# A change to a kernel

A Trainium2 kernel in Tile for eight cores. Each change is traced through the code before it is run; then its result is given, and at the end why.

## The inputs

From the reference program:

~~~python
kernel_name = 'mk_xattn_ffn_d1_seqx_r4_42dba7'
~~~

The reference program's inputs, by name, type and shape, before any split over the cores:

~~~text
x: bfloat16 [4, 512, 512]
ctx_2048: bfloat16 [4, 512, 512]
L0_xattn_q_w: bfloat16 [512, 2048]
L0_xattn_q_b: bfloat16 [2048]
L0_xattn_k_w: bfloat16 [512, 2048]
L0_xattn_k_b: bfloat16 [2048]
L0_xattn_v_w: bfloat16 [512, 2048]
L0_xattn_v_b: bfloat16 [2048]
L0_xattn_ki_w: bfloat16 [512, 2048]
L0_xattn_ki_b: bfloat16 [2048]
L0_xattn_vi_w: bfloat16 [512, 2048]
L0_xattn_vi_b: bfloat16 [2048]
L0_xattn_o_w: bfloat16 [2048, 512]
L0_xattn_o_b: bfloat16 [512]
L0_xattn_nq_s: bfloat16 [2048]
L0_xattn_nkt_s: bfloat16 [2048]
L0_xattn_nki_s: bfloat16 [2048]
L0_ffn_w1: bfloat16 [1408, 512]
L0_ffn_w2: bfloat16 [512, 1408]
L0_ffn_w3: bfloat16 [1408, 512]
~~~

## The kernel

This version passes the check below.

~~~python
import math
from contextlib import ExitStack
import concourse.bass as bass
import concourse.tile as tile
from concourse import mybir
from concourse.libnrt import (
    PhysicalAddress,
    get_dma_mask_from_physical,
    logical_to_physical_core_id,
)
BF = mybir.dt.bfloat16
F32 = mybir.dt.float32
ALU = mybir.AluOpType
ACT = mybir.ActivationFunctionType
AX = mybir.AxisListType
ET = mybir.EngineType
P = 128
NH = 8
MAGIC = 12582912.0
SAFE = 76.0
GROUP = [list(range(8))]
def input_shard_spec():
    pair = ("core_a", "core_b")
    every = ("core_a", "core_b", "hbm")
    spec = {
        "x": (pair, None, None),
        "ctx_2048": (pair, None, None),
        "L0_xattn_o_w": ("hbm", None),
        "L0_ffn_w1": (every, None),
        "L0_ffn_w3": (every, None),
        "L0_ffn_w2": (every, None),
    }
    for n in ("q", "k", "v", "ki", "vi"):
        spec[f"L0_xattn_{n}_w"] = (None, "hbm")
        spec[f"L0_xattn_{n}_b"] = ("hbm",)
    for n in ("nq_s", "nkt_s", "nki_s"):
        spec[f"L0_xattn_{n}"] = ("hbm",)
    return spec
def _target(arm, rank):
    base = arm.logical - arm.logical % 8
    phys = logical_to_physical_core_id(base + rank, arm.node_id_4)
    pa = PhysicalAddress.from_phys(phys, node_id=arm.node_id_4)
    return pa, get_dma_mask_from_physical(int(arm) % 128, phys)
def kernel(tc, ins, outs):
    nc = tc.nc
    with ExitStack() as es:
        _body(tc, nc, ins, outs[0], es)
def _body(tc, nc, ins, out, es):
    x = ins["x"]
    ctx = ins["ctx_2048"]
    W = {n: ins[f"L0_xattn_{n}_w"] for n in ("q", "k", "v", "ki", "vi", "o")}
    w1, w2, w3 = ins["L0_ffn_w1"], ins["L0_ffn_w2"], ins["L0_ffn_w3"]
    hh = nc.sync.partition_id() & 1
    cp = es.enter_context(tc.sbuf_pool(name="const", bufs=1))
    wp = es.enter_context(tc.sbuf_pool(name="work", bufs=2))
    absr = cp.tile([1, 8, 4], F32, name="absr")
    wall = cp.tile([P, 8, 2112], BF, name="wall")
    ssr = cp.tile([P, 8], F32, name="ssr")
    colr = cp.tile([P, 4], F32, name="colr")
    por = [cp.tile([P, 512], F32, name=f"por{i}") for i in range(2)]
    fin = [cp.tile([P, 7, 256], BF, name=f"fin{i}") for i in range(4)]
    es.enter_context(tc.manual_schedule(engines={ET.PE, ET.Activation, ET.DVE, ET.Pool}))
    ones = cp.tile([P, P], BF, name="ones")
    nc.vector.memset(ones[:], 1.0)
    zeros = cp.tile([P, 64], BF, name="zeros")
    nc.vector.memset(zeros[:], 0.0)
    ident = cp.tile([P, P], BF, name="ident")
    nc.gpsimd.memset(ident[:], 0.0)
    nc.gpsimd.affine_select(
        out=ident[:], in_=ident[:], compare_op=ALU.not_equal, fill=1.0,
        base=0, pattern=[[-1, P]], channel_multiplier=1)
    onesf = cp.tile([P, P], F32, name="onesf")
    nc.vector.memset(onesf[:], 1.0)
    epsb = cp.tile([P, 4], F32, name="epsb")
    nc.vector.memset(epsb[:, 0:1], 1e-5)
    nc.vector.memset(epsb[:, 1:2], 2048 * 1e-6)
    nc.vector.memset(epsb[:, 2:3], math.log(2048.0 / math.sqrt(128.0)))
    nc.vector.memset(epsb[:, 3:4], -MAGIC)
    mhalf = cp.tile([P, 1], F32, name="mhalf")
    nc.vector.memset(mhalf[:], -0.5)
    ind = cp.tile([P, 4, 2], BF, name="ind")
    nc.vector.memset(ind[:, 0:2, 0:1], 1.0)
    nc.vector.memset(ind[:, 0:2, 1:2], 0.0)
    nc.vector.memset(ind[:, 2:4, 0:1], 0.0)
    nc.vector.memset(ind[:, 2:4, 1:2], 1.0)
    nc.vector.memset(ind[0:1, 2, 0:1], 1.0)
    nc.vector.memset(ind[0:1, 2, 1:2], 0.0)
    for f in fin[:3]:
        nc.vector.memset(f[:], 0.0)
    nc.scalar.preload_act_table_set("natural_log_exp_and_others")
    vec = cp.tile([64, P], BF, name="vec")
    for i, n in ((2, "ki_b"), (5, "nq_s"), (7, "nki_s"), (1, "k_b"), (6, "nkt_s"),
                 (0, "q_b"), (3, "v_b"), (4, "vi_b")):
        (nc.scalar if i in (2, 5, 7, 1) else nc.gpsimd).dma_start(
            out=vec[8 * i:8 * i + 8, :],
            in_=ins[f"L0_xattn_{n}"].rearrange("(h p) -> h p", p=P))
    cx = cp.tile([P, 4, 512], BF, name="cx", tag="cx")
    for i in range(2):
        nc.sync.dma_start(
            out=cx[:, 2 * i:2 * i + 2, :],
            in_=ctx[0, i * 256:(i + 1) * 256].rearrange("(t p) d -> p t d", p=P))
    wt = {}
    def loadw(n, a, b):
        if n not in wt:
            wt[n] = cp.tile([P, 4, 1024], BF, name=f"w{n}", tag=f"w{n}")
        nc.sync.dma_start(out=wt[n][:, :, a:b], in_=W[n].rearrange("(c p) n -> p c n", p=P)[:, :, a:b])
    xs = cp.tile([P, 4, 512], BF, name="xs")
    for i, off in ((0, hh * 256), (1, 256 - hh * 256)):
        nc.sync.dma_start(
            out=xs[:].rearrange("p (t s) d -> p s t d", s=2)[:, i],
            in_=x[0, bass.ds(off, 256), :].rearrange("(t p) d -> p t d", p=P))
    for a, b in ((0, 256), (256, 512), (512, 1024)):
        loadw("ki", a, b)
        loadw("k", a, b)
    loadw("q", 0, 512)
    loadw("q", 512, 1024)
    n1 = cp.tile([P, 2, 512], BF, name="n1")
    n3 = cp.tile([P, 2, 512], BF, name="n3")
    n2 = cp.tile([64, 1408], BF, name="n2")
    nc.sync.dma_start(out=n1[:, 0, :], in_=w1[0:128, :])
    nc.sync.dma_start(out=n1[0:48, 1, :], in_=w1[128:176, :])
    nc.sync.dma_start(out=n3[:, 0, :], in_=w3[0:128, :])
    nc.sync.dma_start(out=n3[0:48, 1, :], in_=w3[128:176, :])
    nc.sync.dma_start(out=n2[:], in_=w2[:, :])
    for n in ("vi", "v"):
        loadw(n, 0, 512)
        loadw(n, 512, 1024)
    ow = cp.tile([P, NH, 512], BF, name="ow")
    nc.sync.dma_start(out=ow[:], in_=W["o"].rearrange("(h p) n -> p h n", p=P))
    ob = cp.tile([P, 512], BF, name="ob")
    nc.sync.dma_start(out=ob[:], in_=ins["L0_xattn_o_b"][:].partition_broadcast(P))
    kT = cp.tile([P, NH, 512], BF, name="kT", tag="kT")
    qT = cp.tile([P, NH, 512], BF, name="qT")
    aTA = cp.tile([P, NH, 256], BF, name="aTA")
    sso = cp.tile([P, 8], F32, name="sso")
    cT = cp.tile([P, 4, 512], BF, name="cT", tag="cT")
    xT = cp.tile([P, 4, 512], BF, name="xT", tag="xT")
    vA = cp.tile([P, 3, NH, 129], BF, name="vA")
    vM = cp.tile([P, NH, 258], BF, name="vM")
    mean = cp.tile([P, 4], F32, name="mean")
    mean127 = cp.tile([P, 4], F32, name="mean127")
    wr = cp.tile([P, 2112], BF, name="wr")
    wm = cp.tile([P, 2112], BF, name="wm")
    xb = cp.tile([P, 2, 512], F32, name="xb", tag="xn")
    nc.gpsimd.memset(fin[3][:], 0.0)
    nc.gpsimd.memset(vA[:, :, :, 128:129], 1.0)
    nc.gpsimd.memset(vM[:, :, 0:129], 0.0)
    nc.gpsimd.memset(vM[0:1, :, 128:129], 1.0)
    nc.gpsimd.memset(vM[:, :, 257:258], 1.0)
    nc.gpsimd.memset(vM[0:1, :, 257:258], 0.0)
    cc = es.enter_context(tc.collective(
        replica_groups=GROUP,
        shared_outs=[absr[:], wall[:], ssr[:], colr[:]] + [b[:] for b in por + fin],
        sems=10,
    ))
    s_abs, s_w, s_ss, s_col, s_p0, s_p1, *s_fin = cc.sems
    s_po = (s_p0, s_p1)
    def to_pair(buf_out, buf_in, sem):
        for arm in tc.SwitchCoreId([ET.Pool], n=128):
            pa, mask = _target(arm, (arm.logical % 8) ^ 1)
            cc.remote_dma(
                buf_out, buf_in, remote_sem=sem, pid=pa.pnc,
                routing_id=pa.rid, dma_engine_mask=mask,
            )
    def from_pair(buf_out, sem):
        cc.wait_inc(sem, 16, acquire=[buf_out])
    def to_rank0(i, buf_in):
        for arm in tc.SwitchCoreId([ET.Pool], n=128):
            me = arm.logical % 8
            if me:
                pa, mask = _target(arm, 0)
                cc.remote_dma(fin[i][:, me - 1, :], buf_in, remote_sem=s_fin[i], pid=pa.pnc,
                              routing_id=pa.rid, dma_engine_mask=mask)
            else:
                total = sum(
                    bin(get_dma_mask_from_physical(
                        logical_to_physical_core_id(arm.logical + r, arm.node_id_4),
                        int(arm) % 128)).count("1")
                    for r in range(1, 8))
                cc.wait_inc(s_fin[i], total, acquire=[fin[i][:]])
    def stats(src, dst):
        st = wp.tile([P, 6], F32, name="bst")
        nc.vector.bn_stats(st[:], src)
        nc.vector.bn_aggr(dst, st[:])
    with tc.psum_pool(name="ps1", bufs=1, reuse_waits="tile") as pp:
        def bank(name="mm"):
            return pp.tile([P, 512], F32, name=name, tag="mm", bufs=5)
        def tbank(shape, name):
            return pp.tile(shape, BF, name=name, tag="tp", bufs=2)
        def transpose_tokens(src, dst, t, pt, evac=None):
            for c in range(4):
                nc.tensor.transpose(pt[:, c, :], src[:, t, c * P:(c + 1) * P], ident[:])
            evac = evac or (nc.vector.tensor_copy if t % 2 else nc.scalar.copy)
            evac(dst[:, :, t * P:(t + 1) * P], pt[:])
        warm = pp.tile([P, P], F32, name="warm", tag="ss", bufs=1)
        def keep_warm(n):
            for i in range(n):
                nc.tensor.matmul(warm[:], ones[:], ones[:], start=True, stop=True)
        keep_warm(26)
        for t in range(4):
            transpose_tokens(cx, cT, t, pp.tile([P, 4, P], BF, name="ptc", tag="mm", bufs=5))
        keep_warm(14)
        pv = tbank([P, 64], "pv")
        nc.tensor.transpose(pv[:], vec[:], ident[0:64, 0:64])
        vecT = cp.tile([P, 8, 8], F32, name="vecT")
        nc.vector.tensor_copy(vecT[:].rearrange("p a b -> p (a b)"), pv[:])
        QB, KB, KIB = vecT[:, 0], vecT[:, 1], vecT[:, 2]
        vb = cp.tile([P, 8], F32, name="vb")
        bnd = cp.tile([P, 3], BF, name="bnd")
        sk = cp.tile([P, 3, 8], F32, name="sk")
        nc.vector.tensor_mul(sk[:, 0], vecT[:, 5], vecT[:, 7])
        nc.vector.tensor_mul(sk[:, 1], vecT[:, 5], vecT[:, 6])
        nc.vector.tensor_mul(sk[:, 2], sk[:, 1], vecT[:, 1])
        nc.vector.tensor_add(vb[:], vecT[:, 3], vecT[:, 4])
        nc.vector.tensor_reduce(bnd[:, 0:1], sk[:, 0:2].rearrange("p a b -> p (a b)"), AX.X, ALU.max,
                                apply_absolute_value=True)
        xn = cp.tile([P, 4, 512], BF, name="xn", tag="xn")
        mv1 = cp.tile([P, 4, 2], F32, name="mv1")
        rs1 = cp.tile([P, 4], F32, name="rs1")
        sqs = {}
        pss = pp.tile([P, 8, NH], F32, name="pss", tag="ss", bufs=1)
        nc.tensor.matmul(pss[:].rearrange("p t h -> p (t h)"), ones[:], zeros[:], start=True, stop=False, skip_group_check=True)
        def proj_k(h):
            ps = bank()
            hs = slice(h * P, (h + 1) * P)
            for c in range(4):
                nc.tensor.matmul(ps[:, 0:257], wt["ki"][:, c, hs], cT[:, c, 0:257],
                                 start=c == 0, stop=c == 3)
            for c in range(4):
                nc.tensor.matmul(ps[:, 257:512], wt["k"][:, c, hs], cT[:, c, 257:512],
                                 start=c == 0, stop=c == 3)
            sq = wp.tile([P, 512], BF, name="sq", bufs=5)
            nc.scalar.activation(sq[:, 0:257], ps[:, 0:257], ACT.Square, bias=KIB[:, h:h + 1])
            nc.scalar.activation(sq[:, 257:512], ps[:, 257:512], ACT.Square, bias=KB[:, h:h + 1])
            if h < 5:
                nc.scalar.activation(kT[:, h, 257:512], ps[:, 257:512], ACT.Identity,
                                     bias=sk[:, 2, h:h + 1], scale=sk[:, 1, h:h + 1])
            if h == 0:
                for t in range(4):
                    stats(xs[:, t, :], mv1[:, t, :])
            nc.vector.tensor_scalar(kT[:, h, 0:257], ps[:, 0:257], KIB[:, h:h + 1],
                                    sk[:, 0, h:h + 1], ALU.add, ALU.mult)
            if h >= 5:
                nc.vector.tensor_scalar(kT[:, h, 257:512], ps[:, 257:512], KB[:, h:h + 1],
                                        sk[:, 1, h:h + 1], ALU.add, ALU.mult)
            sqs[h] = sq
        def proj_q(h):
            ps = bank()
            hs = slice(h * P, (h + 1) * P)
            for c in range(4):
                nc.tensor.matmul(ps[:], wt["q"][:, c, hs], xT[:, c, :], start=c == 0, stop=c == 3)
            sq = wp.tile([P, 512], BF, name="sq", bufs=5)
            nc.scalar.activation(sq[:], ps[:], ACT.Square, bias=QB[:, h:h + 1])
            nc.vector.tensor_scalar(qT[:, h, :], ps[:], QB[:, h:h + 1], None, ALU.add)
            sqs[h] = sq
        def sumsq(h, o):
            for t in range(4):
                nc.tensor.matmul(pss[:, o + t, h:h + 1], sqs[h][:, t * P:(t + 1) * P], ones[:, 0:1],
                                 start=False, stop=h == NH - 1, skip_group_check=True)
        cen = cp.tile([P, 4, 512], BF, name="cen", tag="cx")
        cmb = cp.tile([P, 4, 3], BF, name="cmb")
        def token_means():
            pm = bank("pm")
            for c in range(4):
                for t in range(4):
                    nc.tensor.matmul(pm[:, 2 * c:2 * c + 2], cx[:, t, c * P:(c + 1) * P], ind[:, t, :],
                                     start=t == 0, stop=t == 3)
            pmv = pm[:, 0:8].rearrange("p (c k) -> p c k", k=2)
            nc.vector.tensor_scalar(cmb[:, :, 0], pmv[:, :, 0], 1.0 / 257, None, ALU.mult)
            nc.vector.tensor_scalar(cmb[:, :, 2], pmv[:, :, 1], 1.0 / 255, None, ALU.mult)
        def centre(c):
            for j, (a, b) in enumerate(((0, 257), (257, 512))):
                nc.vector.tensor_scalar(cen[:, c, a:b], cT[:, c, a:b], cmb[:, c, 2 * j:2 * j + 1],
                                        None, ALU.subtract)
        def weight_transpose(k):
            if k < 2:
                src = (n1, n3)[k]
                pt = tbank([P, 4, 176], "ptw")
                for c in range(4):
                    nc.tensor.transpose(pt[:, c, 0:128], src[:, 0, c * P:(c + 1) * P], ident[:])
                    nc.tensor.transpose(pt[:, c, 128:176], src[0:48, 1, c * P:(c + 1) * P], ident[0:48, 0:48])
            else:
                pt = tbank([P, 11, 64], "ptw2")
                for j in range(11):
                    nc.tensor.transpose(pt[:, j, :], n2[:, j * P:(j + 1) * P], ident[0:64, 0:64])
            nc.scalar.activation(wm[:, k * 704:(k + 1) * 704], pt[:].rearrange("p c f -> p (c f)"),
                                 ACT.Abs, accum_out=ab[:, k:k + 1])
            nc.vector.tensor_copy(wr[:, k * 704:(k + 1) * 704], pt[:].rearrange("p c f -> p (c f)"))
        ab = cp.tile([P, 4], F32, name="ab")
        abo = cp.tile([1, 4], F32, name="abo")
        nc.vector.memset(ab[:], 0.0)
        LAG = 3
        for h in range(NH):
            proj_k(h)
            if h >= LAG:
                sumsq(h - LAG, 0)
            if h == 1:
                token_means()
            if h == 1:
                nc.scalar.activation(rs1[:], mv1[:, :, 1], ACT.Ln, bias=epsb[:, 0:1])
                nc.scalar.activation(rs1[:], rs1[:], ACT.Exp, scale=-0.5)
                for t, eng in ((0, nc.vector), (2, nc.gpsimd), (1, nc.vector), (3, nc.gpsimd)):
                    eng.tensor_scalar(
                        xn[:, t, :], xs[:, t, :], mv1[:, t, 0:1], rs1[:, t:t + 1], ALU.subtract, ALU.mult)
            if h >= 4:
                transpose_tokens(xn, xT, h - 4, tbank([P, 4, P], "pt"))
        thr = cp.tile([P, 4], F32, name="thr")
        nthr = cp.tile([P, 4], F32, name="nthr")
        def share_mean():
            pab = bank("pab")
            nc.tensor.matmul(pab[:, 0:4], onesf[:], ab[:], start=True, stop=True)
            nc.vector.tensor_copy(abo[:], pab[0:1, 0:4])
            inc = cc.remote_dma_broadcast_einops(absr[:], abo[:], remote_sem=s_abs, repeat="R p f -> S p R f")
            cc.wait_inc(s_abs, inc, acquire=[absr[:]])
        def thresholds():
            pam = bank("pam")
            nc.tensor.matmul(pam[:, 0:32], onesf[0:1, :], absr[:].rearrange("p r f -> p (r f)"),
                             start=True, stop=True)
            nc.vector.tensor_reduce(mean[:], pam[:, 0:32].rearrange("p (r f) -> p f r", f=4), AX.X, ALU.add)
            nc.vector.tensor_scalar(mean[:], mean[:], 1.0 / (1408 * 512), 1e-5, ALU.mult, ALU.max)
            nc.vector.tensor_scalar(thr[:], mean[:], 0.5 * (1 + 2.0 ** -20), None, ALU.mult)
            nc.vector.tensor_scalar(nthr[:], mean[:], -0.5 * (1 + 2.0 ** -20), None, ALU.mult)
            nc.vector.tensor_scalar(mean127[:], mean[:], 0.5 / 127.0, None, ALU.mult)
        def ternary(k):
            ks = slice(k * 704, (k + 1) * 704)
            nc.scalar.activation(wm[:, ks], wr[:, ks], ACT.Sign, bias=nthr[:, k:k + 1])
            nc.scalar.activation(wr[:, ks], wr[:, ks], ACT.Sign, bias=thr[:, k:k + 1])
            nc.gpsimd.tensor_tensor(wm[:, ks], wm[:, ks], wr[:, ks], ALU.add)
        for h in range(NH):
            proj_q(h)
            if h == 0:
                for k in range(NH - LAG, NH):
                    sumsq(k, 0)
            if h >= LAG:
                sumsq(h - LAG, 4)
            if h in (1, 2, 3):
                weight_transpose(h - 1)
            if h == 6:
                share_mean()
            if 1 <= h < 5:
                centre(h - 1)
            if h == 5:
                nc.vector.tensor_copy(cmb[:, :, 1:2], cen[:, :, 256:257])
                nc.vector.memset(cen[:, :, 256:257], 0.0)
        pc = bank("pc")
        def const_values(n, a, b):
            o = 0 if n == "vi" else 16
            w = b - a
            for h in range(NH):
                hs = slice(h * P, (h + 1) * P)
                for c in range(4):
                    nc.tensor.matmul(pc[:, o + w * h:o + w * h + w], wt[n][:, c, hs], cmb[:, c, a:b],
                                     start=c == 0, stop=c == 3)
        def proj_v(t):
            n = "vi" if t < 2 else "v"
            dst = (vA[:, 0, :, 0:128], vA[:, 1, :, 0:128], vM[:, :, 129:257], vA[:, 2, :, 0:128])[t]
            for hf in range(2):
                ps = bank()
                for c in range(4):
                    nc.tensor.matmul(ps[:], cen[:, c, t * P:(t + 1) * P],
                                     wt[n][:, c, hf * 512:(hf + 1) * 512], start=c == 0, stop=c == 3)
                src = ps[:].rearrange("p (b d) -> p b d", d=P)
                (nc.scalar.copy if hf else nc.vector.tensor_copy)(dst[:, hf * 4:hf * 4 + 4], src)
        sumsq(NH - 3, 4)
        sumsq(NH - 2, 4)
        const_values("vi", 0, 2)
        sumsq(NH - 1, 4)
        own_ss = cp.tile([P, 8], F32, name="own_ss")
        hmax = cp.tile([P, 8], F32, name="hmax")
        nc.vector.tensor_reduce(own_ss[:], pss[:], AX.X, ALU.add)
        nc.vector.tensor_copy(sso[:, 0:4], own_ss[:, 0:4])
        nc.vector.tensor_copy(sso[:, 4:8:2], own_ss[:, 5:8:2])
        nc.vector.tensor_copy(sso[:, 5:8:2], own_ss[:, 4:8:2])
        to_pair(ssr[:], sso[:], s_ss)
        nc.vector.tensor_reduce(hmax[:], pss[:], AX.X, ALU.max)
        from_pair(ssr[:], s_ss)
        pcv = pc[:, 0:16].rearrange("p (h k) -> p h k", k=2)
        cv = cp.tile([P, 8], F32, name="cv")
        v256 = cp.tile([P, 8], BF, name="v256")
        nc.vector.tensor_copy(v256[:], pcv[:, :, 1])
        proj_v(0)
        for i in range(2):
            p8 = bank("p8")
            for h in range(4):
                nc.tensor.matmul(p8[0:1, h * P:(h + 1) * P], v256[:, 4 * i + h:4 * i + h + 1], ident[:],
                                 start=True, stop=True)
            nc.scalar.copy(vM[0:1, 4 * i:4 * i + 4, 0:128],
                           p8[0:1, :].rearrange("p (h d) -> p h d", d=P))
        const_values("v", 2, 3)
        rt = cp.tile([P, 8], F32, name="rt")
        rb = cp.tile([P, 2, 512], BF, name="rb")
        dg = cp.tile([P, 8, P], BF, name="dg")
        nc.vector.tensor_add(rt[:], ssr[:], own_ss[:])
        nc.scalar.activation(rt[:], rt[:], ACT.Ln, bias=epsb[:, 1:2])
        nc.scalar.activation(rt[:], rt[:], ACT.Exp, scale=-0.5)
        for t in range(8):
            nc.vector.tensor_scalar(dg[:, t, :], ident[:], rt[:, t:t + 1], None, ALU.mult)
        proj_v(1)
        thresholds()
        for i in range(2):
            pb = bank("pb")
            for t in range(4):
                nc.tensor.matmul(pb[:, t * P:(t + 1) * P], ones[:], dg[:, 4 * i + t, :], start=True, stop=True)
            nc.scalar.copy(rb[:, i, :], pb[:])
        def scale_qk(eng, h):
            eng.tensor_tensor(kT[:, h, :], kT[:, h, :], rb[:, 0, :], ALU.mult)
            eng.tensor_tensor(qT[:, h, :], qT[:, h, :], rb[:, 1, :], ALU.mult)
        for h in range(6, NH):
            scale_qk(nc.gpsimd, h)
        scale_qk(nc.vector, 0)
        ternary(0)
        proj_v(2)
        scale_qk(nc.vector, 1)
        ternary(1)
        proj_v(3)
        ternary(2)
        scale_qk(nc.vector, 2)
        nc.vector.tensor_add(cv[:], vb[:], pcv[:, :, 0])
        nc.vector.tensor_add(cv[:], cv[:], pc[:, 16:24])
        chl = cp.tile([P, 8, 2], BF, name="chl")
        nc.vector.tensor_copy(chl[:, :, 0], cv[:])
        nc.vector.tensor_sub(chl[:, :, 1], cv[:], chl[:, :, 0])
        for h in range(3, 6):
            scale_qk(nc.vector, h)
        nc.vector.tensor_mul(hmax[:], hmax[:], rt[:])
        nc.vector.tensor_mul(hmax[:], hmax[:], rt[:])
        nc.vector.tensor_reduce(bnd[:, 1:3], hmax[:].rearrange("p (a b) -> p a b", a=2), AX.X, ALU.max)
    escale = 2048.0 / math.sqrt(128.0)
    aTB = cp.tile([P, NH, 512], BF, name="aTB", tag="wvi")
    rec = cp.tile([P, NH, 4, 2], F32, name="rec")
    x2 = cp.tile([P, 2, 512], F32, name="x2", tag="cx")
    poo = cp.tile([P, 2, 512], F32, name="poo", tag="wki")
    xcs = cp.tile([P, 2, 512], F32, name="xcs", tag="xT")
    xqs = cp.tile([P, 2, 2, 512], BF, name="xqs", tag="cT")
    am = cp.tile([P, 2], F32, name="am")
    st4 = cp.tile([P, 2, 4], F32, name="st4")
    sqj = cp.tile([P, 512], BF, name="sqj")
    mx = cp.tile([P, 2], F32, name="mx")
    qsc = cp.tile([P, 2], F32, name="qsc")
    sc = cp.tile([P, 2, 2], F32, name="sc")
    def flip(pt, u, evac=nc.scalar.copy):
        h, half = u % NH, u // NH
        for qc in range(2):
            nc.tensor.transpose(pt[:, qc, :], ohs[u][:, qc, :], ident[:])
        dst = aTB[:, h, bass.ds(guard[0], 256)] if half else aTA[:, h, :]
        evac(dst, pt[:, 0:2].rearrange("p t q -> p (t q)"))
    def oproj(ps, s, heads=range(NH)):
        aT = (aTA, aTB)[s // 2]
        for h in heads:
            nc.tensor.matmul(ps, aT[:, h, (s % 2) * P:(s % 2 + 1) * P], ow[:, h, :],
                             start=h == 0, stop=h == NH - 1)
    def send_partial(t, ps):
        nc.scalar.copy(poo[:, t, :], ps)
        to_pair(por[t][:], poo[:, t, :], s_po[t])
        from_pair(por[t][:], s_po[t])
    def chain0():
        xt, xc = x2[:, 0, :], xcs[:, 0, :]
        mv, rs = st4[:, 0, 0:2], st4[:, 0, 3:4]
        a, q = am[:, 0:1], qsc[:, 0:1]
        nc.gpsimd.tensor_tensor(xt, xt, por[0][:], ALU.add)
        yield
        stats(xt, mv)
        nc.gpsimd.tensor_scalar(rs, mv[:, 1:2], 1e-5, None, ALU.add)
        nc.gpsimd.tensor_tensor(rs, rs, mhalf[:], ALU.pow)
        yield
        nc.vector.tensor_scalar(xc, xt, mv[:, 0:1], None, ALU.subtract)
        nc.vector.tensor_reduce(mx[:, 0:1], xc, AX.X, ALU.max, apply_absolute_value=True)
        nc.vector.tensor_scalar(a, mx[:, 0:1], rs, 1e-5, ALU.mult, ALU.max)
        nc.vector.reciprocal(q, a)
        nc.vector.tensor_scalar(q, q, rs, 127.0, ALU.mult, ALU.mult)
        nc.vector.tensor_scalar(xc, xc, q, MAGIC, ALU.mult, ALU.add)
        nc.vector.tensor_scalar(xqs[:, 0, 0, :], xc, MAGIC, None, ALU.subtract)
        nc.vector.tensor_scalar(sc[:, 0, :], mean127[:, 0:2], a, None, ALU.mult)
        yield
    def chain(t):
        xt, xc = x2[:, t, :], xcs[:, t, :]
        sm, nm, ssx, rs = (st4[:, t, i:i + 1] for i in range(4))
        a, q = am[:, t:t + 1], qsc[:, t:t + 1]
        nc.vector.scalar_tensor_tensor(xt, xt, 0.0, por[t][:], ALU.add, ALU.add, accum_out=sm)
        yield
        nc.vector.tensor_scalar(nm, sm, -1.0 / 512, None, ALU.mult)
        nc.vector.tensor_scalar(xc, xt, nm, None, ALU.add)
        nc.scalar.activation(sqj[:], xt, ACT.Square, bias=nm, accum_out=ssx)
        nc.gpsimd.tensor_scalar(rs, ssx, 1.0 / 512, 1e-5, ALU.mult, ALU.add)
        nc.gpsimd.tensor_tensor(rs, rs, mhalf[:], ALU.pow)
        nc.vector.tensor_reduce(mx[:, t:t + 1], xc, AX.X, ALU.max, apply_absolute_value=True)
        yield
        nc.vector.tensor_scalar(a, mx[:, t:t + 1], rs, 1e-5, ALU.mult, ALU.max)
        nc.vector.reciprocal(q, a)
        nc.vector.tensor_scalar(q, q, rs, 127.0, ALU.mult, ALU.mult)
        nc.vector.tensor_scalar(xc, xc, q, MAGIC, ALU.mult, ALU.add)
        nc.vector.tensor_scalar(xqs[:, 0, t, :], xc, MAGIC, None, ALU.subtract)
        nc.vector.tensor_scalar(sc[:, t, :], mean127[:, 0:2], a, None, ALU.mult)
        yield
    PTs, ohs, late, guard = {}, {}, [], []
    def finish_values():
        if late:
            o, v, r, a = late.pop()
            nc.vector.scalar_tensor_tensor(o, v, r, a, ALU.mult, ALU.add)
    NU = 2 * NH
    with tc.psum_pool(name="ps2", bufs=1, reuse_waits="tile") as pp:
        def scores(u):
            h, half = u % NH, u // NH
            PTs[u] = wp.tile([P, 4, 256], BF, name="PT", bufs=3)
            s2 = pp.tile([P, 4, 256], F32, name="s2", tag="s", bufs=2)
            for kc in range(4):
                nc.tensor.matmul(s2[:, kc, :], kT[:, h, kc * P:(kc + 1) * P],
                                 qT[:, h, half * 256:half * 256 + 256], start=True, stop=True)
            nc.scalar.activation(PTs[u][:], s2[:], ACT.Exp, scale=escale)
        def values(u, qc):
            h, half = u % NH, u // NH
            if qc == 0:
                ohs[u] = wp.tile([P, 2, P], BF, name="oh", bufs=4)
            PT = PTs[u]
            qs = slice(qc * P, (qc + 1) * P)
            av = pp.tile([P, 512], F32, name="av", tag="av", bufs=3)
            mm = lambda o, k, v, **kw: nc.tensor.matmul(o, PT[:, k, qs], v, skip_group_check=True, **kw)
            mm(av[:, 0:258], 2, vM[:, h, :], start=True, stop=False)
            mm(av[:, 0:129], 0, vA[:, 0, h, :], start=False, stop=False)
            mm(av[:, 0:129], 1, vA[:, 1, h, :], start=False, stop=False)
            mm(av[:, 129:258], 3, vA[:, 2, h, :], start=False, stop=True)
            avv = av[:, 0:258].rearrange("p (a b) -> p a b", a=2)
            r = rec[:, h, 2 * half + qc, :]
            nc.vector.reciprocal(r, avv[:, :, 128])
            finish_values()
            tmp = wp.tile([P, P], F32, name="tmp", bufs=3)
            nc.vector.tensor_scalar(tmp[:], avv[:, 0, 0:128], r[:, 0:1], None, ALU.mult)
            late.append((ohs[u][:, qc, :], avv[:, 1, 0:128], r[:, 1:2], tmp[:]))
        def small(name):
            return pp.tile([P, 512], F32, name=name, tag="av", bufs=3)
        col = cp.tile([P, 4], F32, name="col")
        hl = cp.tile([P, 2, 4], BF, name="hl")
        def const_col():
            pr = small("pr")
            for j in range(4):
                for h in range(NH):
                    nc.tensor.matmul(pr[:, 2 * j:2 * j + 2], ow[:, h, j * P:(j + 1) * P], chl[:, h, :],
                                     start=h == 0, stop=h == NH - 1)
            prs = cp.tile([P, 8], F32, name="prs")
            nc.vector.tensor_copy(prs[:], pr[:, 0:8])
            prv = prs[:].rearrange("p (j k) -> p j k", k=2)
            nc.vector.tensor_add(col[:], prv[:, :, 0], prv[:, :, 1])
            to_pair(colr[:], col[:], s_col)
            from_pair(colr[:], s_col)
            return cc.remote_dma_broadcast_einops(wall[:], wm[:], remote_sem=s_w, repeat="R p f -> S p R f")
        def const_row():
            pr2 = small("pr2")
            for j in range(4):
                for k in range(2):
                    nc.tensor.matmul(pr2[:, j * P:(j + 1) * P], hl[:, k, j:j + 1].to_broadcast([P, P]),
                                     ident[:], start=k == 0, stop=k == 1)
            crow = cp.tile([P, 512], F32, name="crow")
            nc.scalar.copy(crow[:], pr2[:])
            nc.gpsimd.tensor_tensor(crow[:], crow[:], ob[:], ALU.add)
            for t in range(2):
                nc.gpsimd.tensor_tensor(xb[:, t, :], xs[:, 2 * t, :], crow[:], ALU.add)
        def const_split():
            nc.vector.tensor_add(col[:], col[:], colr[:])
            nc.vector.tensor_copy(hl[:, 0, :], col[:])
            nc.vector.tensor_sub(hl[:, 1, :], col[:], hl[:, 0, :])
        bm = cp.tile([1, 4], F32, name="bm")
        spare = cp.tile([1, 1], mybir.dt.int32, name="spare")
        def bound_rows():
            pb = small("pbnd")
            for i in range(3):
                nc.tensor.matmul(pb[0:1, i * P:(i + 1) * P], bnd[:, i:i + 1], ident[:], start=True, stop=True)
            nc.vector.tensor_reduce(bm[:, 0:3], pb[0:1, 0:3 * P].rearrange("p (a b) -> p a b", a=3),
                                    AX.X, ALU.max)
            nc.vector.tensor_mul(bm[:, 3:4], bm[:, 0:1], bm[:, 0:1])
            nc.vector.scalar_tensor_tensor(bm[:, 3:4], bm[:, 3:4], bm[:, 1:2], bm[:, 2:3], ALU.mult, ALU.mult)
            nc.vector.tensor_scalar(bm[:, 3:4], bm[:, 3:4], (SAFE / escale) ** 2, -256.0, ALU.is_lt, ALU.mult)
            nc.vector.tensor_scalar(spare[:], bm[:, 3:4], 256.0, None, ALU.add)
        def guarded():
            qm = cp.tile([P, 2], F32, name="qm")
            qr = cp.tile([P, 2], F32, name="qr")
            qp = cp.tile([P, 512], BF, name="qp", tag="n1")
            qt = cp.tile([P, 4, P], BF, name="qt", tag="n3")
            qo = cp.tile([P, P], F32, name="qo")
            qb = cp.tile([P, P], BF, name="qb")
            def head(h):
                for qc in range(4):
                    q0 = qc * P
                    s1 = pp.tile([P, 512], F32, name="s1", tag="av", bufs=3)
                    nc.tensor.matmul(s1[:], qT[:, h, q0:q0 + P], kT[:, h, :], start=True, stop=True)
                    for i, (a, b) in enumerate(((0, 257), (257, 512))):
                        nc.vector.tensor_reduce(qm[:, i:i + 1], s1[:, a:b], AX.X, ALU.max)
                    nc.vector.tensor_scalar(qm[:], qm[:], -escale, None, ALU.mult)
                    for i, (a, b) in enumerate(((0, 257), (257, 512))):
                        nc.scalar.activation(qp[:, a:b], s1[:, a:b], ACT.Exp, scale=escale, bias=qm[:, i:i + 1])
                    pt = pp.tile([P, 4, P], BF, name="ptg", tag="tp", bufs=1)
                    for kc in range(4):
                        nc.tensor.transpose(pt[:, kc, :], qp[:, kc * P:(kc + 1) * P], ident[:])
                    nc.scalar.copy(qt[:], pt[:])
                    av = pp.tile([P, 512], F32, name="avg", tag="av", bufs=3)
                    mm = lambda o, k, v, **kw: nc.tensor.matmul(o, qt[:, k, :], v, skip_group_check=True, **kw)
                    mm(av[:, 0:258], 2, vM[:, h, :], start=True, stop=False)
                    mm(av[:, 0:129], 0, vA[:, 0, h, :], start=False, stop=False)
                    mm(av[:, 0:129], 1, vA[:, 1, h, :], start=False, stop=False)
                    mm(av[:, 129:258], 3, vA[:, 2, h, :], start=False, stop=True)
                    avv = av[:, 0:258].rearrange("p (a b) -> p a b", a=2)
                    nc.vector.reciprocal(qr[:], avv[:, :, 128])
                    nc.vector.tensor_scalar(qo[:], avv[:, 0, 0:128], qr[:, 0:1], None, ALU.mult)
                    nc.vector.scalar_tensor_tensor(qb[:], avv[:, 1, 0:128], qr[:, 1:2], qo[:], ALU.mult, ALU.add)
                    pf = pp.tile([P, 4, P], BF, name="ptf", tag="tp", bufs=1)
                    nc.tensor.transpose(pf[:, 0, :], qb[:], ident[:])
                    aT = (aTA, aTB)[qc // 2]
                    nc.scalar.copy(aT[:, h, (qc % 2) * P:(qc % 2 + 1) * P], pf[:, 0, :])
            with tc.If(guard[0] != 0):
                with tc.For_i(0, NH, 1) as i:
                    head(i)
        scores(0)
        ch0 = chain0()
        for u in range(NU):
            if u == NH + 2:
                finish_values()
                guarded()
            if u + 1 < NU:
                scores(u + 1)
            if u + 2 == NU:
                nc.scalar.preload_act_table_set("silu_and_others")
            values(u, 0)
            if u > 1:
                pt = pp.tile([P, 2, P], BF, name="pt", tag="tp", bufs=1)
                flip(pt, u - 2, nc.vector.tensor_copy if u == NU - 1 else nc.scalar.copy)
            values(u, 1)
            if u == 2:
                bound_rows()
            if u == 5:
                guard.append(nc.values_load(
                    spare[:], min_val=0, max_val=256,
                    skip_runtime_bounds_check_because="a comparison gives 0 or 1, so this is 0 or 256"))
            if u == 1:
                inc_w = const_col()
            if u == 5:
                const_split()
            if u == 6:
                const_row()
                cc.wait_inc(s_w, inc_w, acquire=[wall[:]])
            if u == NH + 2:
                pA = small("pA")
                oproj(pA[:], 1)
                send_partial(0, pA[:])
            if u == NH + 3:
                pB = small("pB")
                oproj(pB[:], 0)
                nc.vector.tensor_add(x2[:, 0, :], xb[:, 0, :], pB[:])
            if u in (12, 14):
                next(ch0)
        finish_values()
    with tc.psum_pool(name="ps3", bufs=1, reuse_waits="tile") as pp:
        def bank(name="mm"):
            return pp.tile([P, 512], F32, name=name, tag="mm", bufs=6)
        def tbank(shape, name):
            return pp.tile(shape, BF, name=name, tag="tp", bufs=2)
        yos = cp.tile([P, 2, 512], BF, name="yos", tag="kT")
        xqTs = {}
        def transpose_in(t):
            pt = tbank([P, 4, P], "pt")
            for c in range(4):
                nc.tensor.transpose(pt[:, c, :], xqs[:, 0, t, c * P:(c + 1) * P], ident[:])
            xqT = xqs[:, 1, t, :].rearrange("p (c q) -> p c q", q=P)
            nc.scalar.copy(xqT, pt[:])
            xqTs[t] = xqT
        hus, hms, hqs, gs = {}, {}, {}, {}
        def up_mm(t, nb):
            rr = slice(2 * nb, 2 * nb + 2)
            g1, g3 = bank("g1"), bank("g3")
            for g, o in ((g1, 0), (g3, 704)):
                for c in range(4):
                    nc.tensor.matmul(g[:, 0:352], xqTs[t][:, c, :],
                                     wall[:, rr, o + c * 176:o + (c + 1) * 176],
                                     start=c == 0, stop=c == 3)
            if nb == 0:
                hus[t] = cp.tile([P, 1408], F32, name="hu", tag=("wv", "wk")[t])
                hms[t] = wp.tile([P, 4], F32, name="hm")
            gs[t, nb] = g1, g3
        def up_silu(t, nb):
            g1, g3 = gs[t, nb]
            sl = wp.tile([P, 352], F32, name="sl", bufs=3)
            nc.scalar.activation(sl[:], g1[:, 0:352], ACT.Silu, scale=sc[:, t, 0:1])
            gs[t, nb] = sl, g3
        def up_mul(t, nb):
            sl, g3 = gs[t, nb]
            nc.vector.tensor_mul(hus[t][:, nb * 352:(nb + 1) * 352], sl[:], g3[:, 0:352])
        def up_max(t, nb):
            hslice = hus[t][:, nb * 352:(nb + 1) * 352]
            nc.vector.tensor_reduce(hms[t][:, nb:nb + 1], hslice, AX.X, ALU.max, apply_absolute_value=True)
        cos = {}
        def chain_mid(t):
            hu = hus[t]
            ha = wp.tile([P, 1], F32, name="ha")
            hs = wp.tile([P, 1], F32, name="hs")
            co = wp.tile([P, 1], F32, name="co")
            nc.vector.tensor_reduce(ha[:], hms[t][:], AX.X, ALU.max)
            nc.vector.tensor_scalar(ha[:], ha[:], sc[:, t, 1:2], 1e-5, ALU.mult, ALU.max)
            nc.vector.reciprocal(hs[:], ha[:])
            nc.vector.tensor_scalar(hs[:], hs[:], sc[:, t, 1:2], 127.0, ALU.mult, ALU.mult)
            if not t:
                hqs[2] = cp.tile([P, 2, 1408], BF, name="hq", tag="wq")
            hq = hqs[2][:, t]
            for i, (a, b) in enumerate(((0, 512), (512, 1024), (1024, 1408))):
                nc.vector.tensor_scalar(hu[:, a:b], hu[:, a:b], hs[:], MAGIC, ALU.mult, ALU.add)
                if t and i != 1:
                    nc.vector.tensor_scalar(hq[:, a:b], hu[:, a:b], MAGIC, None, ALU.subtract)
                elif t:
                    nc.scalar.activation(hq[:, a:b], hu[:, a:b], ACT.Identity, bias=epsb[:, 3:4])
            nc.vector.tensor_mul(co[:], ha[:], mean127[:, 2:3])
            cos[t] = co
            hqs[t] = hq
        def late_round(a, b):
            nc.scalar.activation(hqs[0][:, a:b], hus[0][:, a:b], ACT.Identity, bias=epsb[:, 3:4])
        hqTs = cp.tile([P, 2, 11, P], BF, name="hqTs")
        def transpose_mid(t):
            for a, b in ((0, 4), (4, 8), (8, 11)):
                pt = tbank([P, 4, P], "pth")
                for j in range(a, b):
                    nc.tensor.transpose(pt[:, j - a, :], hqs[t][:, j * P:(j + 1) * P], ident[:])
                nc.scalar.copy(hqTs[:, t, a:b, :], pt[:, 0:b - a, :])
        outv = out[:].flatten_outer_dims().rearrange("(r t p) d -> t p r d", t=2, p=P)
        def down(t, i, a, b):
            py = bank("py")
            for j in range(11):
                nc.tensor.matmul(
                    py[:, 0:b - a], hqTs[:, t, j, :],
                    wall[:, a // 64:b // 64, 1408 + j * 64:1408 + (j + 1) * 64],
                    start=j == 0, stop=j == 10)
            yo = yos[:, t, a:b]
            nc.vector.scalar_tensor_tensor(yo, py[:, 0:b - a], cos[t][:], x2[:, t, a:b], ALU.mult, ALU.add)
            to_rank0(i, yo)
            stores.append((t, i, a, b))
        stores = []
        flip(tbank([P, 4, P], "pt"), NU - 2, nc.vector.tensor_copy)
        pC = bank("pC")
        oproj(pC[:], 3, range(4))
        flip(tbank([P, 4, P], "pt"), NU - 1, nc.vector.tensor_copy)
        next(ch0)
        oproj(pC[:], 3, range(4, NH))
        send_partial(1, pC[:])
        pD = bank("pD")
        oproj(pD[:], 2)
        transpose_in(0)
        nc.vector.tensor_add(x2[:, 1, :], xb[:, 1, :], pD[:])
        ch1 = chain(1)
        next(ch1)
        up_mm(0, 0)
        up_silu(0, 0)
        next(ch1)
        up_mul(0, 0)
        up_mm(0, 1)
        up_silu(0, 1)
        next(ch1)
        up_mul(0, 1)
        up_max(0, 0)
        up_mm(0, 2)
        up_silu(0, 2)
        up_mul(0, 2)
        up_max(0, 1)
        transpose_in(1)
        up_mm(0, 3)
        up_silu(0, 3)
        up_mul(0, 3)
        up_max(0, 2)
        up_max(0, 3)
        chain_mid(0)
        for nb in range(4):
            up_mm(1, nb)
            up_silu(1, nb)
            if nb < 3:
                late_round((0, 512, 1024)[nb], (512, 1024, 1408)[nb])
            up_mul(1, nb)
            if nb:
                up_max(1, nb - 1)
        up_max(1, 3)
        transpose_mid(0)
        chain_mid(1)
        down(0, 0, 0, 256)
        down(0, 1, 256, 512)
        transpose_mid(1)
        down(1, 2, 0, 256)
        down(1, 3, 256, 512)
        for arm in tc.SwitchCoreId([ET.SP], n=128):
            if arm.logical % 8 == 0:
                for t, i, a, b in stores:
                    nc.sync.dma_start(out=outv[t, :, 0, a:b], in_=yos[:, t, a:b])
                    nc.sync.dma_start(out=outv[t, :, 1:8, a:b], in_=fin[i][:])
~~~

## The check

Each version is built for the chip and then run in the instruction-level simulator with its race detector on. The run must end, and the outputs must be finite and agree with the reference within bounds. A version can fail by a data race, a semaphore race, a deadlock, NaN or inf, wrong values, a read of memory that it has not written, or a refusal by the build. The simulator fills memory that was never written with NaN and refuses most reads of bytes that still belong to an earlier tile. Tile gives a tile its slot at its first write; tiles of one tag take their slots in the order in which the code first writes them, while other ready work may be reordered; a deadlock over slots is found when the kernel is built. The race detector takes semaphore waits and drains, with what follows from them, as order. Queue order serves between TensorE's matmuls and transposes, except in the row-tile case below; on another engine it does not order a compute instruction's write after an earlier compute instruction's read, whatever the distance. It also counts as data races, when nothing orders them, two engines on one PSUM bank and 32-partition quadrant, reads included; two matmuls from different row tiles of one tiling mode into one bank and quadrant; and two Pool instructions in which different Q7 cores both read or both write the same 16 partitions, the cores being counted from each operand's start partition. A wait on an engine's compute instruction covers its earlier compute instructions. Most reads of SBUF or PSUM bytes last written under another tensor's name are refused, padding included.

## Change 1, to the kernel above

~~~diff
--- before.py
+++ after.py
@@ -335,13 +335,16 @@
                 sumsq(h - LAG, 4)
             if h in (1, 2, 3):
                 weight_transpose(h - 1)
-            if h == 6:
+            if h == 4:
                 share_mean()
             if 1 <= h < 5:
                 centre(h - 1)
             if h == 5:
                 nc.vector.tensor_copy(cmb[:, :, 1:2], cen[:, :, 256:257])
                 nc.vector.memset(cen[:, :, 256:257], 0.0)
+        def scale_qk(eng, h):
+            eng.tensor_tensor(kT[:, h, :], kT[:, h, :], rb[:, 0, :], ALU.mult)
+            eng.tensor_tensor(qT[:, h, :], qT[:, h, :], rb[:, 1, :], ALU.mult)
         pc = bank("pc")
         def const_values(n, a, b):
             o = 0 if n == "vi" else 16
@@ -351,7 +354,7 @@
                 for c in range(4):
                     nc.tensor.matmul(pc[:, o + w * h:o + w * h + w], wt[n][:, c, hs], cmb[:, c, a:b],
                                      start=c == 0, stop=c == 3)
-        def proj_v(t):
+        def proj_v(t, bank):
             n = "vi" if t < 2 else "v"
             dst = (vA[:, 0, :, 0:128], vA[:, 1, :, 0:128], vM[:, :, 129:257], vA[:, 2, :, 0:128])[t]
             for hf in range(2):
@@ -378,7 +381,14 @@
         cv = cp.tile([P, 8], F32, name="cv")
         v256 = cp.tile([P, 8], BF, name="v256")
         nc.vector.tensor_copy(v256[:], pcv[:, :, 1])
-        proj_v(0)
+        thresholds()
+        ternary(0)
+        proj_v(0, bank)
+        rt = cp.tile([P, 8], F32, name="rt")
+        rtb = cp.tile([P, 8], BF, name="rtb")
+        nc.vector.tensor_add(rt[:], ssr[:], own_ss[:])
+        nc.scalar.activation(rt[:], rt[:], ACT.Ln, bias=epsb[:, 1:2])
+        nc.scalar.activation(rtb[:], rt[:], ACT.Exp, scale=-0.5)
         for i in range(2):
             p8 = bank("p8")
             for h in range(4):
@@ -386,45 +396,17 @@
                                  start=True, stop=True)
             nc.scalar.copy(vM[0:1, 4 * i:4 * i + 4, 0:128],
                            p8[0:1, :].rearrange("p (h d) -> p h d", d=P))
-        const_values("v", 2, 3)
-        rt = cp.tile([P, 8], F32, name="rt")
         rb = cp.tile([P, 2, 512], BF, name="rb")
-        dg = cp.tile([P, 8, P], BF, name="dg")
-        nc.vector.tensor_add(rt[:], ssr[:], own_ss[:])
-        nc.scalar.activation(rt[:], rt[:], ACT.Ln, bias=epsb[:, 1:2])
-        nc.scalar.activation(rt[:], rt[:], ACT.Exp, scale=-0.5)
-        for t in range(8):
-            nc.vector.tensor_scalar(dg[:, t, :], ident[:], rt[:, t:t + 1], None, ALU.mult)
-        proj_v(1)
-        thresholds()
         for i in range(2):
             pb = bank("pb")
             for t in range(4):
-                nc.tensor.matmul(pb[:, t * P:(t + 1) * P], ones[:], dg[:, 4 * i + t, :], start=True, stop=True)
-            nc.scalar.copy(rb[:, i, :], pb[:])
-        def scale_qk(eng, h):
-            eng.tensor_tensor(kT[:, h, :], kT[:, h, :], rb[:, 0, :], ALU.mult)
-            eng.tensor_tensor(qT[:, h, :], qT[:, h, :], rb[:, 1, :], ALU.mult)
-        for h in range(6, NH):
-            scale_qk(nc.gpsimd, h)
-        scale_qk(nc.vector, 0)
-        ternary(0)
-        proj_v(2)
-        scale_qk(nc.vector, 1)
+                nc.tensor.matmul(pb[:, t * P:(t + 1) * P], rtb[:, 4 * i + t:4 * i + t + 1].to_broadcast([P, P]),
+                                 ident[:], start=True, stop=True)
+            (nc.vector.tensor_copy if i else nc.scalar.copy)(rb[:, i, :], pb[:])
+        const_values("v", 2, 3)
         ternary(1)
-        proj_v(3)
-        ternary(2)
-        scale_qk(nc.vector, 2)
         nc.vector.tensor_add(cv[:], vb[:], pcv[:, :, 0])
         nc.vector.tensor_add(cv[:], cv[:], pc[:, 16:24])
-        chl = cp.tile([P, 8, 2], BF, name="chl")
-        nc.vector.tensor_copy(chl[:, :, 0], cv[:])
-        nc.vector.tensor_sub(chl[:, :, 1], cv[:], chl[:, :, 0])
-        for h in range(3, 6):
-            scale_qk(nc.vector, h)
-        nc.vector.tensor_mul(hmax[:], hmax[:], rt[:])
-        nc.vector.tensor_mul(hmax[:], hmax[:], rt[:])
-        nc.vector.tensor_reduce(bnd[:, 1:3], hmax[:].rearrange("p (a b) -> p a b", a=2), AX.X, ALU.max)
     escale = 2048.0 / math.sqrt(128.0)
     aTB = cp.tile([P, NH, 512], BF, name="aTB", tag="wvi")
     rec = cp.tile([P, NH, 4, 2], F32, name="rec")
@@ -492,11 +474,15 @@
         nc.vector.tensor_scalar(xqs[:, 0, t, :], xc, MAGIC, None, ALU.subtract)
         nc.vector.tensor_scalar(sc[:, t, :], mean127[:, 0:2], a, None, ALU.mult)
         yield
-    PTs, ohs, late, guard = {}, {}, [], []
+    PTs, ohs, tmps, late, guard = {}, {}, {}, [], []
     def finish_values():
         if late:
-            o, v, r, a = late.pop()
-            nc.vector.scalar_tensor_tensor(o, v, r, a, ALU.mult, ALU.add)
+            u, qc, avv, r = late.pop()
+            nc.vector.tensor_tensor(tmps[u][:, qc], avv[:, :, 0:128],
+                                    r.rearrange("p (a o) -> p a o", o=1).to_broadcast([P, 2, P]), ALU.mult)
+            if qc:
+                (nc.vector if u == NU - 1 else nc.gpsimd).tensor_tensor(
+                    ohs[u][:], tmps[u][:, :, 0], tmps[u][:, :, 1], ALU.add)
     NU = 2 * NH
     with tc.psum_pool(name="ps2", bufs=1, reuse_waits="tile") as pp:
         def scores(u):
@@ -511,6 +497,7 @@
             h, half = u % NH, u // NH
             if qc == 0:
                 ohs[u] = wp.tile([P, 2, P], BF, name="oh", bufs=4)
+                tmps[u] = wp.tile([P, 2, 2, P], F32, name="tmp", bufs=2)
             PT = PTs[u]
             qs = slice(qc * P, (qc + 1) * P)
             av = pp.tile([P, 512], F32, name="av", tag="av", bufs=3)
@@ -523,9 +510,7 @@
             r = rec[:, h, 2 * half + qc, :]
             nc.vector.reciprocal(r, avv[:, :, 128])
             finish_values()
-            tmp = wp.tile([P, P], F32, name="tmp", bufs=3)
-            nc.vector.tensor_scalar(tmp[:], avv[:, 0, 0:128], r[:, 0:1], None, ALU.mult)
-            late.append((ohs[u][:, qc, :], avv[:, 1, 0:128], r[:, 1:2], tmp[:]))
+            late.append((u, qc, avv, r))
         def small(name):
             return pp.tile([P, 512], F32, name=name, tag="av", bufs=3)
         col = cp.tile([P, 4], F32, name="col")
@@ -541,8 +526,6 @@
             prv = prs[:].rearrange("p (j k) -> p j k", k=2)
             nc.vector.tensor_add(col[:], prv[:, :, 0], prv[:, :, 1])
             to_pair(colr[:], col[:], s_col)
-            from_pair(colr[:], s_col)
-            return cc.remote_dma_broadcast_einops(wall[:], wm[:], remote_sem=s_w, repeat="R p f -> S p R f")
         def const_row():
             pr2 = small("pr2")
             for j in range(4):
@@ -608,43 +591,68 @@
             with tc.If(guard[0] != 0):
                 with tc.For_i(0, NH, 1) as i:
                     head(i)
+        def vbank():
+            return small("pv")
+        scale_qk(nc.vector, 0)
+        proj_v(1, vbank)
         scores(0)
+        scale_qk(nc.vector, 1)
+        ternary(2)
+        scale_qk(nc.gpsimd, 6)
+        inc_w = cc.remote_dma_broadcast_einops(wall[:], wm[:], remote_sem=s_w, repeat="R p f -> S p R f")
+        scale_qk(nc.gpsimd, 7)
+        proj_v(2, vbank)
+        scores(1)
+        scale_qk(nc.vector, 2)
+        proj_v(3, vbank)
+        for h in range(3, 6):
+            scale_qk(nc.vector, h)
+        chl = cp.tile([P, 8, 2], BF, name="chl")
+        nc.vector.tensor_copy(chl[:, :, 0], cv[:])
+        nc.vector.tensor_sub(chl[:, :, 1], cv[:], chl[:, :, 0])
+        nc.vector.tensor_mul(hmax[:], hmax[:], rtb[:])
+        nc.vector.tensor_mul(hmax[:], hmax[:], rtb[:])
+        nc.vector.tensor_reduce(bnd[:, 1:3], hmax[:].rearrange("p (a b) -> p a b", a=2), AX.X, ALU.max)
         ch0 = chain0()
         for u in range(NU):
             if u == NH + 2:
                 finish_values()
                 guarded()
-            if u + 1 < NU:
+            if 1 <= u and u + 1 < NU:
                 scores(u + 1)
             if u + 2 == NU:
                 nc.scalar.preload_act_table_set("silu_and_others")
             values(u, 0)
             if u > 1:
                 pt = pp.tile([P, 2, P], BF, name="pt", tag="tp", bufs=1)
-                flip(pt, u - 2, nc.vector.tensor_copy if u == NU - 1 else nc.scalar.copy)
+                flip(pt, u - 2, nc.scalar.copy if u % 2 else nc.vector.tensor_copy)
             values(u, 1)
             if u == 2:
                 bound_rows()
+            if u == 4:
+                const_col()
             if u == 5:
                 guard.append(nc.values_load(
                     spare[:], min_val=0, max_val=256,
                     skip_runtime_bounds_check_because="a comparison gives 0 or 1, so this is 0 or 256"))
-            if u == 1:
-                inc_w = const_col()
-            if u == 5:
+            if u == 7:
+                cc.wait_inc(s_w, inc_w, acquire=[wall[:]])
+                from_pair(colr[:], s_col)
                 const_split()
-            if u == 6:
+            if u == 8:
                 const_row()
-                cc.wait_inc(s_w, inc_w, acquire=[wall[:]])
             if u == NH + 2:
                 pA = small("pA")
                 oproj(pA[:], 1)
-                send_partial(0, pA[:])
+                nc.scalar.copy(poo[:, 0, :], pA[:])
             if u == NH + 3:
+                to_pair(por[0][:], poo[:, 0, :], s_po[0])
                 pB = small("pB")
                 oproj(pB[:], 0)
                 nc.vector.tensor_add(x2[:, 0, :], xb[:, 0, :], pB[:])
-            if u in (12, 14):
+            if u == NH + 5:
+                from_pair(por[0][:], s_po[0])
+            if u in (13, 14):
                 next(ch0)
         finish_values()
     with tc.psum_pool(name="ps3", bufs=1, reuse_waits="tile") as pp:
~~~

### Trace

1. The diff, in order:
 - `share_mean()` moves from h == 6 to h == 4.
 - `scale_qk` is defined earlier, and `proj_v` takes `bank` as a parameter.
 - `thresholds()` and `ternary(0)` come before `proj_v(0, bank)`.
 - `dg` goes. `rtb` (bf16) feeds `rb` through a stationary broadcast, one `rb` half being evacuated by VectorE.
 - `proj_v(1..3)`, `ternary(2)`, most scales, `chl` and the `hmax` products move into pool ps2, on tag "av".
 - `finish_values` uses `tmps` ([P,2,2,P], bufs=2), one broadcast multiply per qc and one add per u, on Pool except at u = 15.
 - The `wall` broadcast moves ahead of the u loop; `const_col` goes to u == 4, both waits and `const_split` to u == 7, `const_row` to u == 8.
 - The first partial is copied at u = 10, sent at 11 and waited for at 13. `ch0` steps at 13 and 14. Flip engines alternate.

2. Is `ab` complete at h == 4? `if h in (1, 2, 3): weight_transpose(h - 1)` fills columns 0, 1, 2 by h = 3, and column 3 is memset. Pool then sits in `cc.wait_inc(s_abs, ...)`. No Pool work of the remaining q trips is needed meanwhile, and every core sends before it waits. Closed.

3. PSUM tag "mm" (5 slots) in ps1: `pc` keeps one until `nc.vector.tensor_add(cv[:], cv[:], pc[:, 16:24])`, still inside ps1. `pam`, two `ps`, two `p8` and two `pb` rotate over the other four. `pam` needs `absr`, whose wait is earlier on Pool. VectorE runs v256, the thresholds, the hf = 0 copy, then the `rt` add, which needs `from_pair(ssr[:], s_ss)`. On Pool the `sso` send and that wait precede `ternary(0)`'s add. No engine waits on something queued behind its own waiter.

4. Does `rtb` give the old values? Before, ones.T @ diag(rt) left rt[n] in column n. Now the stationary operand is `rtb[:, 4*i+t]` repeated across 128 columns and the moving one is `ident`: out[m, n] = sum over k of rtb[k]·ident[k, n] = rtb[n]. `dg` was bf16 too, so the rounding is comparable. `rt` keeps the logarithm, and later `hmax` multiplies use `rtb`, so no reader takes the logarithm for the root. The first `rtb` write, the Exp activation, precedes all its readers.

5. Closures: `scale_qk` reads `rb` at call time, and the first call is in ps2, after `rb` is filled. `proj_v(0, bank)` gets ps1's function; the other three get `vbank`, which returns `small("pv")` from ps2. Thus no tile of a closed pool is requested.

6. Tags shared with operands now read later. `aTB` has tag "wvi", and `proj_v(1, vbank)` reads `wt["vi"]` after that tile() call. The slot passes at the first write, which is flip(8) at u = 10 or the guarded block just before it, both after the read. `x2` has tag "cx", where `cen` is still read by `proj_v(3)`; its first write is at u = 11. `hu` takes "wv" in ps3. Each new holder is written later than the old one's last read.

7. Prologue of ps2: banks are s 2×2, av 3, tp 1, eight in all. Six `pv` tiles pass through three av slots, each evacuated in turn by VectorE or ScalarE. `scores(0)` follows scale 0 and `scores(1)` follows scale 1. In the loop `1 <= u` skips u = 0, and u = 1 issues scores(2). Scales 3 to 5 are queued on VectorE, 6 and 7 on Pool, all before the loop. PT has three slots: at u = 1 PT0 is done with, while PT1 and PT2 live. Scores reach 15 at u = 14.

8. The `wall` send: all three ternary adds on `wm` are queued on Pool before the broadcast. Its wait at u == 7 needs only the eight cores' sends, made before their loops. `chl` is written before `const_col` at u == 4, and `bnd` before `bound_rows` at u == 2. The `colr` send at 4 precedes the wait at 7 on every core, and `const_split` follows that wait, so neither wait can be met by another increment: s_w and s_col are separate.

9. Shapes in `finish_values`: `avv[:, :, 0:128]` is [P,2,128], `r` becomes [P,2,1] and is broadcast to [P,2,P], `tmps[u][:, qc]` is [P,2,P]. One PSUM and one SBUF input on VectorE stays within the PSUM rule in the Trainium skill (at most one PSUM tensor input). The Pool add reads `tmps[u][:, :, 0]` and `[:, :, 1]`, both SBUF, and writes `ohs[u]`; Pool touches no PSUM. The value is av0·r0 + av1·r1, as before.

10. Can the slots of `tmps` (2) or av (3) close a cycle? tmps[u] is first written in values(u,1), and its Pool add is queued in values(u+1,0). tmps[7] waits for add(5), queued in values(6,0), ahead of the Pool waits at u == 7. tmps[9] waits for add(7), queued after those waits, which depend on earlier remote sends alone. For av, after values(4,1) only av(4,1) is pending; `pr` takes one slot and av(5,0) another, after which `finish_values()` frees the pending one. At u = 10 the pending one is drained before `guarded()`.

11. Flips: at u the transposes read ohs[u-2], whose add was queued at values(u-1,0). Even u evacuates on VectorE, with the register offset in `aTB`, a form the u = 15 flip already used there. At u = 15 add(14) is on Pool, and the final `finish_values()` does add(15) on VectorE before flip(15) in ps3. aTA's last flip is at u = 9, before `oproj(pA[:], 1)` at 10.

12. First partial: `poo` is copied at 10, sent at 11 and waited for at 13, then `next(ch0)` reads por[0]. The peer's send at 11 needs only Pool waits from u = 7, so the pair cannot block each other. x2[:, 0] is written at 11 from `xb`, which `const_row` fills at 8. The third step of `ch0` remains in ps3.

13. Space: `tmps` takes 2×2048 against 3×512, `rtb` about 32, and `dg` gives back 2048: about +544 bytes. Adding the tiles by tag gives roughly 205,800 bytes per partition against about 212,800 usable, a gap of about 7,000.

14. Nothing found stands as a fault. The riskiest new access is the Pool add on `tmps` and `ohs` feeding TensorE across Pool's blocking waits. It closes on the order in `values`, where `finish_values()` for u−1 is queued before the flip of u−2 and before the waits at the end of trip 7. The remaining doubt is the builder's treatment of the 3-D broadcast and of late tag releases. The forecast is a pass.

Verdict before the run: it passes the check (chance of passing: 82 in 100).

### Result

The version passed the check.

## Why change 1 passed

A near version deadlocked:

~~~text
concourse.bass_interp.DeadlockException: Deadlock detected!
Core 0, ins I-913, BassTilePoolBoundary (release boundary of pool ps1) from kernel.py::185 deadlocked waiting for instruction I-1003, InstTensorTensor from kernel.py::608 to complete in instruction I-913
Core 0, ins I-913, BassTilePoolBoundary (release boundary of pool ps1) from kernel.py::185 deadlocked waiting for instruction I-1004, InstTensorTensor from kernel.py::609 to complete in instruction I-913
Core 0, ins I-913, BassTilePoolBoundary (release boundary of pool ps1) from kernel.py::185 deadlocked waiting for instruction I-3094, BassTileRelease from test.py::544 to start in instruction I-913
[cut]
~~~

From that version to this one:

~~~diff
--- before.py
+++ after.py
@@ -406,4 +406,6 @@
         const_values("v", 2, 3)
         ternary(1)
+        nc.vector.tensor_add(cv[:], vb[:], pcv[:, :, 0])
+        nc.vector.tensor_add(cv[:], cv[:], pc[:, 16:24])
     escale = 2048.0 / math.sqrt(128.0)
     aTB = cp.tile([P, NH, 512], BF, name="aTB", tag="wvi")
@@ -606,6 +608,4 @@
         for h in range(3, 6):
             scale_qk(nc.vector, h)
-        nc.vector.tensor_add(cv[:], vb[:], pcv[:, :, 0])
-        nc.vector.tensor_add(cv[:], cv[:], pc[:, 16:24])
         chl = cp.tile([P, 8, 2], BF, name="chl")
         nc.vector.tensor_copy(chl[:, :, 0], cv[:])
~~~

The change moves `proj_v(1)` to `proj_v(3)` and all eight `scale_qk` calls into pool ps2. The bank behind `pc` belongs to ps1, where the tags "mm", "tp" and "ss" hold 5 + 2 + 1 = 8 banks. Its last readers are the two adds into `cv`. In this version `nc.vector.tensor_add(cv[:], cv[:], pc[:, 16:24])` is the last VectorE line before ps1 closes, and `const_values("v", 2, 3)` stands ahead of it.

The near version put the same two adds after `scale_qk(nc.vector, h)` for heads 3 to 5, inside ps2. VectorE keeps code order under `manual_schedule`, so they sat behind the evacuations of the `pv` tiles. Those need ps2 banks, and `pc` keeps one of the eight banks until the adds have run. The message shows the other half: the "release boundary of pool ps1", I-913, waits for I-1003 and I-1004, two consecutive InstTensorTensor from lines 608 and 609, which is where the second hunk, starting at line 606, has these adds. The closing half of the ring is inferred, since the message is cut.

The deciding rule, from the message and the code: a pool's boundary waits for every reader of its tiles, and a tile keeps its bank until its last reader has run, so under `manual_schedule` such a reader may not be queued behind work of the next pool that needs that bank. The deadlock was found at build, so nothing reached a chip.

The trace in hindsight. The forecast was right, but the decisive place got half a line. Step 3 notes that `pc` keeps its bank until the `cv` add, "still inside ps1", and never asks what an add beyond that boundary would do; step 14 names the Pool add as riskiest.

Step 1 says "most scales" move into ps2; all eight do. Other false steps are on `cc.wait_inc`, which here only declares a count and holds no engine:
- Step 2, "Pool then sits in": it does not; accesses to `absr` wait.
- Step 3, "whose wait is earlier on Pool": the `pam` matmul, which reads `absr`, waits on TensorE.
- Step 3, "that wait precede": only the send precedes; the `rt` add waits on VectorE.
- Step 10, "queued after those waits": neither holds Pool; add(7) waits for `colr` through VectorE, where its multiply is queued behind `const_split`.
- Step 12, "needs only Pool waits from u = 7": the send needs the `poo` copy.
- Step 14, "Pool's blocking waits": the `cc.wait_inc` calls are none.

The space total recounts to 205,824 bytes, about 7,000 under the limit. The pass settles the broadcast and tag-release doubts for the build.

To carry over. When work is moved from one PSUM pool into the next under a manual schedule, list the last reader of every tile of the closing pool and check that none is queued on an in-order engine behind work that needs the new pool's banks.
